# A change to a kernel

A Trainium2 kernel in raw Bass. Each change is traced through the code before it is run; then its result is given, and at the end why.

## The inputs

From the reference program:

~~~python
kernel_name = 'mk_seq_preln_d1_jaxref_r8_d3a063'
~~~

The reference program's inputs, by name, type and shape:

~~~text
L0_attn_hidden_states: float32 [16, 256, 128]
L0_attn_attn_norm_w: float32 [128]
L0_attn_Wq: float32 [128, 64]
L0_attn_Wk: float32 [128, 64]
L0_attn_Wv: float32 [128, 128]
L0_attn_Wg: float32 [128, 128]
L0_attn_Wgk1: float32 [128, 16]
L0_attn_Wgk2: float32 [16, 64]
L0_attn_bgk2: float32 [64]
L0_attn_gnorm_w: float32 [32]
L0_attn_Wo: float32 [128, 128]
L0_attn_mlp_norm_w: float32 [128]
L0_attn_W_gate: float32 [128, 352]
L0_attn_W_up: float32 [128, 352]
L0_attn_W_down: float32 [352, 128]
L0_ffn_ew: float32 [6, 3]
L0_ffn_act_w: float32 [6]
L0_ffn_We: float32 [20, 128, 128]
L0_ffn_be: float32 [20, 128]
L0_ffn_Wq: float32 [6, 128, 128]
L0_ffn_Wk: float32 [6, 128, 128]
L0_ffn_Wv: float32 [6, 128, 128]
L0_ffn_Wo: float32 [6, 128, 128]
L0_ffn_ln_g: float32 [128]
L0_ffn_ln_b: float32 [128]
~~~

## The kernel

This version passes the check below. Parts that the changes do not touch are left out, as marked.

~~~python
from contextlib import ExitStack
import numpy as np
import concourse.bass as bass
from concourse import mybir
ALU = mybir.AluOpType
ACT = mybir.ActivationFunctionType
AX_X = mybir.AxisListType.X
F32 = mybir.dt.float32
F32R = mybir.dt.float32r
BF16 = mybir.dt.bfloat16
U32 = mybir.dt.uint32
P = 128
D = 128
BATCH, T = 16, 256
TILES = BATCH * T // P
# ... lines 16 to 20 left out
MLP = 352
MT = 3
MROWS = [128, 128, MLP - 256]
TPI = 4
TOK = TPI * P
ITERS = TILES // TPI
BPI = TOK // T
NODES, MAX_PREV, EDGES = 6, 5, 20
H, DH = 8, 16
PAIRS = H // 2
KT = T // P
# ... lines 32 to 36 left out
JH = H // 2
HALF = P // 2
PARTS = 3
KROWS = PARTS * DH
MROW = 3
MCOLS = 2 * MROW * JH
UNITS = 8
S_AT, M_AT, X_AT, D_AT, Z_AT, W_AT = 2, 3, 4, 5, 6, 7
STACKS = 5
VALS = 3
# ... lines 47 to 52 stand in the diff
    for c in range(NODES):
        n = min(c + 1, MAX_PREV)
        s = c - n
        out.append(dict(e=(at + n - 1, at, at + n // 2), src=(c - 1, s, s + n // 2)))
        at += n
# ... lines 58 to 65 stand in the diff
    def at(self, n):
        return n * self.events + self.place
C_ID, C_CUM, C_MASK, C_MEAN, C_HEAD, C_STATE, C_SIGN, C_END = 0, 128, 256, 768, 896, 900, 1028, 1029
def constants():
    c = np.zeros((P, C_END), np.float32)
# ... lines 71 to 81 left out
def build(nc, a, consts, out):
    ds = bass.ds
    with ExitStack() as ctx:
# ... lines 85 to 88 left out
        bank = [ctx.enter_context(nc.psum_tensor(f"bank{n}", [P, 512], F32)) for n in range(8)]
        def quads(n):
            return bank[n][:, :].rearrange("p (t d) -> p t d", t=4)
        cst = sb("cst", [P, C_END])
        ident = cst[:, C_ID:C_ID + P]
# ... lines 94 to 100 left out
        xT = sb("xT", [P, TILES * P])
# ... lines 102 to 104 left out
        wgu = sb("wgu", [P, 2, MLP])
        wd = sb("wd", [P, MT, D])
# ... lines 107 to 132 left out
            def carve(*dims, rows=P):
                n = int(np.prod(dims))
                v = region[0:rows, at[0]:at[0] + n]
                at[0] += n
                assert at[0] <= UW, at[0]
                if len(dims) == 2:
                    v = v.rearrange("p (a b) -> p a b", a=dims[0])
                elif len(dims) == 3:
                    v = v.rearrange("p (a b c) -> p a b c", a=dims[0], b=dims[1])
                return v
            return carve, at
        carve, used = carver()
# ... lines 145 to 147 left out
        hT = carve(TOK)
# ... lines 149 to 151 left out
        eb = carve(TOK)
        qke = carve(TOK)
        qe, ke = qke[0:QK, :], qke[QK:2 * QK, :]
        qbd = carve(GH, TOK)[QK:2 * QK]
        vsb = carve(TPI, D)
        sg = carve(TOK)
        keT = carve(TPI, QK)
        am = carve(TPI, GH * P)
        kvs = carve(BPI, 3, D, rows=QK)
        osb = carve(TOK)
        sq = carve(TOK)
        later = used[0]
# ... lines 164 to 170 stand in the diff
        until = used[0]
        bst = carve(TPI, 6)
        mv = carve(2, TPI)
        sm = carve(3, TPI)
# ... lines 175 to 190 stand in the diff
        wgk1 = carve(RANK)
        wgk1T = carve(P, rows=RANK)
        wgk2 = carve(QK, rows=RANK)
        assert used[0] <= until
        wqkv_raw = xT[:, 0:3 * NODES * D].rearrange("p (j c n) -> p j c n", j=3, c=NODES)
        wo_raw = xT[:, 18 * D:24 * D].rearrange("p (c n) -> p c n", c=NODES)
        weT = xT[:, 24 * D:30 * D].rearrange("p (b n) -> p b n", b=2)
        be_rows = xT[0:EDGES, 30 * D:31 * D]
# ... lines 199 to 201 left out
        carve, used = carver()
# ... lines 203 to 212 left out
        fve = carve(KT)
        fr = carve(KT)
        frt = carve(3, KT)
        node = carve(LIVE, NODES - 1, T)
        used[0] = max(used[0], first_end)
# ... lines 218 to 223 stand in the diff
            one, events = sem(name), events.split()
            return {e: Event(one, k + 1, len(events)) for k, e in enumerate(events)}
        L = names("x_first x_half x_in const_in wa_in gk_in wo_in mlp_in cols_in nodew_in scal_in ln_in")
        S = names("wa_ok we_t we_c fold_ps fold_ok be_c "
                  "bias_w am0 eps_ok one_ok ones_ok heads_ok scaled_ok prep_d")
        A = names("xn_ok h_ok hT_ps hT_ok z_ps b_ps eb_ok qkp_ps qke_ok qbd_ok "
                  "v_ps v_ok g_ps eg_ok sg_ok keT_ps keT_ok kv_ps am_ok "
                  "n_ok nT_ps nT_ok gate_ps up_ps eg2_ok si_ok hid_ok y_ps res_ok x1_ok xn2_ok "
                  "xT_ps xT_ok t1_ok xa_ok")
        B = names("qk_ps v_ps2 qk_ok hi_ok lo_ok vals_ok s_ps max_ok mhi_ok mrest_ok mmid_ok mlo_ok mt_ps mt_ok x_ps exp_ok pv_ok "
# ... lines 234 to 236 left out
        A.update(chain("ln2", "bn2 sm2 sd2 mv2 ve3_ok r3l r3a r3b r3c rstd3_ok"))
# ... lines 238 to 253 left out
        def slots(eng, body, prepare={}):
# ... lines 255 to 258 left out
            with eng.Fori(3, ITERS - 1) as n:
                body(n + 1, n, n - 1, n - 2)
            for n in range(ITERS - 1, ITERS + 2):
                body(*(m if m < ITERS else None for m in (n + 1, n, n - 1, n - 2)))
# ... lines 263 to 277 left out
        def node_slots(body):
            for t in range(EARLY, STEPS + W_AT):
                body(*stages(t))
        def stages(t):
            return (t, *(at_slot(t, n) for n in (0, S_AT, M_AT, X_AT, D_AT, Z_AT, W_AT)))
# ... lines 283 to 291 left out
        def final_norm(eng, z):
# ... lines 293 to 295 left out
            eng.tensor_scalar(fve, fag[:, :, 1], 1.0, FFN_LN_EPS, ALU.mult, ALU.add).then_inc(B["fve_ok"].sem, 1)
        def final_root(eng, z):
# ... lines 298 to 307 left out
            eng.tensor_tensor(fr, frt[:, 0, :], frt[:, 1, :], ALU.add).then_inc(B["fr_ok"].sem, 1)
            eng.wait_ge(B["fr_ok"].sem, B["fr_ok"].at(f))
            eng.tensor_tensor(fmean, fmean, fr, ALU.mult).then_inc(B["fnb_ok"].sem, 1)
        def final_scale(eng, w):
            f = w.f
            tiles = xall[:, ds(f * KT, KT), :]
# ... lines 314 to 316 left out
            eng.tensor_tensor(fyn, fyn, lng[:, 1:2, :].to_broadcast([P, KT, D]), ALU.add).then_inc(B["fb_ok"].sem, 1)
            eng.wait_ge(B["fb_ok"].sem, B["fb_ok"].at(f))
            eng.tensor_tensor(tiles, fyn, tiles, ALU.add).then_inc(B["out_ok"], 1)
        block = ctx.enter_context(nc.Block())
        @block.sync
        def _(sp):
# ... lines 323 to 333 left out
            sp.dma_start(wgu[:, 0, :], a["L0_attn_W_gate"]).then_inc(L["mlp_in"], 16)
            sp.dma_start(wgu[:, 1, :], a["L0_attn_W_up"]).then_inc(L["mlp_in"], 16)
            sp.dma_start(wd[:, 0:2, :], a["L0_attn_W_down"][0:256, :].rearrange("(m p) d -> p m d", p=P)).then_inc(L["mlp_in"], 16)
            sp.dma_start(wd[0:MROWS[2], 2, :], a["L0_attn_W_down"][256:MLP, :]).then_inc(L["mlp_in"], 16)
# ... lines 338 to 344 left out
            def stack(a):
# ... lines 346 to 348 left out
                for blk, (k, q) in enumerate(((K_HI, Q_HI), (K_HI, Q_LO), (K_LO, Q_HI))):
# ... lines 350 to 353 left out
                    for s in range(2):
                        to = HALF * s + DH * blk
                        sp.dma_start(st[r][to:to + DH, :, :].bitcast(F32),
                                     hl[a.n % 2][HALF * s:HALF * s + HALF, k:q + 1:q - k, :].bitcast(F32))\
                            .then_inc(stacked[r], 16)
            def maxima_rows(m):
# ... lines 360 to 365 left out
                for s in range(2):
                    of = s * MROW * JH
                    sp.dma_start(mst[m.n % 2][HALF * s:HALF * s + MROW, :, :], mrows[m.n % 2][of:of + MROW * JH, :]).then_inc(m_in[m.n % 2], 16)
            def phase(t, a, s, m, x, d, z, w):
                if m is not None:
                    maxima_rows(m)
                if a is not None:
                    stack(a)
            for t in range(EARLY):
                phase(*stages(t))
            node_slots(phase)
# ... lines 377 to 380 left out
        def _(pool):
# ... lines 382 to 392 left out
            pool.tensor_copy(identb[:, :], ident).then_inc(S["ones_ok"], 1)
            def first(f, i, k, j):
# ... lines 395 to 403 left out
                if k is not None:
                    pool.wait_ge(A["rstd2_ok"].sem, A["rstd2_ok"].at(k))
                    pool.tensor_tensor(nn, x2, rr2.unsqueeze(2).to_broadcast([P, TPI, D]), ALU.mult).then_inc(A["n_ok"], 1)
                if k is not None:
                    tiles = xall[:, ds(TPI * k, TPI), :]
                    pool.tensor_tensor(tiles, x2, tiles, ALU.add).then_inc(A["res_ok"], 1)
            def split(a):
                to = hl[a.n % 2]
# ... lines 412 to 415 left out
                pool.tensor_tensor(to[:, 0::2, :], qk[a.n % 2], one_col[:, :].unsqueeze(2).to_broadcast([P, 2, T]), ALU.mult)\
                    .then_inc(B["hi_ok"], 1)
                pool.wait_ge(B["hi_ok"], a.n + 1)
                pool.tensor_tensor(to[:, 1::2, :], qk[a.n % 2], to[:, 0::2, :].bitcast(F32), ALU.subtract)\
# ... lines 420 to 457 left out
            slots(pool, first, {-1: stack_heads, 0: scale_outputs, ITERS - 1: value_ones})
            def phase(t, a, s, m, x, d, z, w):
                if m is not None:
                    split_maxima(m)
                if w is not None and w.last and w.n < STEPS - 1:
                    final_scale(pool, w)
                    pool.wait_ge(B["out_ok"], w.f + 1)
                    pool.dma_start(out_d[w.f], xall[:, w.f * KT:w.f * KT + KT, :]).then_inc(B["out_stored"], 16)
                here = z is not None and z.last and z.n < STEPS - 1
                if here:
                    final_norm(pool, z)
                    final_root(pool, z)
                if a is not None:
                    split(a)
            pool.wait_ge(L["ln_in"], 32)
            for t in range(EARLY):
                phase(*stages(t))
            node_slots(phase)
            pool.wait_ge(B["out_stored"], 16 * (BATCH - 1))
        @block.scalar
        def _(act):
# ... lines 479 to 482 left out
            act.activation(wgk1T, bank[6][0:RANK, 0:P], ACT.Copy).then_inc(S["gk1_c"].sem, 1)
            act.preload_act_table_set(LOGS)
            def first(f, i, k, j):
                if i is not None:
                    act.wait_ge(A["qke_ok"], i + 1)
                    for h in range(GH):
                        n = act.activation(qbd[:, h, :], qe, ACT.Copy, scale=head_mask[:, h:h + 1])
                    n.then_inc(A["qbd_ok"], 1)
                    act.wait_ge(A["keT_ps"], i + 1)
                    act.activation(keT, bank[2][:, 0:TPI * QK].rearrange("p (t k) -> p t k", t=TPI), ACT.Copy).then_inc(A["keT_ok"], 1)
                if k is not None:
                    act.wait_ge(A["x2_ok"].sem, A["x2_ok"].at(k))
                    for t in range(TPI):
                        n = act.activation(nn[:, t, :], x2[:, t, :], ACT.Square, accum_out=ss[:, t:t + 1])
                    n.then_inc(A["ss_ok"].sem, 1)
                    inverse_root(ve2, rr2, k, "ve2_ok", "r2l", "r2a")
                    if f is None and i is None:
                        phase(*stages(0))
                if f is not None:
                    inverse_root(ve, rr, f, "ve_ok", "rl", "ra")
                if isinstance(i, int) and i == 1:
                    transposed_weights()
                if j is not None:
                    gate_tanh(j, 0)
                    gate_tanh(j, 1)
                    if f is None and i is None and k is None:
                        phase(*stages(2))
                if i is not None:
                    act.wait_ge(A["g_ps"], i + 1)
                    act.activation(sg, bank[0][:, :], ACT.Tanh, scale=0.5).then_inc(A["eg_ok"], 1)
                if j is not None:
                    gate_tanh(j, 2)
                if k is not None:
                    act.wait_ge(A["nT_ps"], k + 1)
                    if j is not None:
                        act.wait_ge(A["up_ps"], j * MT + MT)
                    act.activation(nT, bank[5][:, :], ACT.Copy).then_inc(A["nT_ok"], 1)
# ... lines 520 to 526 stand in the diff
                    act.wait_ge(A["e_ok"].sem, A["e_ok"].at(f))
                    act.activation(za, za, ACT.Ln, bias=1.0).then_inc(A["l_ok"].sem, 1)
                if i is not None:
                    act.wait_ge(A["o_ps"].sem, A["o_ps"].at(i))
                    act.activation(osb, bank[0][:, :], ACT.Copy).then_inc(A["o_ok"].sem, 1)
# ... lines 532 to 539 stand in the diff
                    act.wait_ge(A["ms_ps"].sem, A["ms_ps"].at(i))
                    act.activation(sq, bank[5][:, :], ACT.Ln, bias=eps_col[:, 0:1]).then_inc(A["msl_ok"].sem, 1)
                    act.wait_ge(A["msl_ok"].sem, A["msl_ok"].at(i))
                    act.activation(sq, sq, ACT.Exp, scale=-0.5).then_inc(A["rstd_ok"].sem, 1)
                if f is not None:
                    act.wait_ge(A["b_ps"], f + 1)
                    act.activation(eb, bank[1][:, :], ACT.Exp, scale=sign_col).then_inc(A["eb_ok"], 1)
# ... lines 547 to 553 stand in the diff
                act.wait_ge(sems[log].sem, sems[log].at(n))
                act.activation(r, r, ACT.Exp, scale=-0.5).then_inc(sems[done].sem, 1)
            def copy_qk(a):
                act.wait_ge(B["qk_ps"], a.n + 1)
                old = at_slot(a.n, 2)
                if old is not None:
# ... lines 560 to 573 stand in the diff
                for c in range(NODES):
                    act.wait_ge(S["we_t"], c + 1)
                    if c >= 2:
                        act.wait_ge(S["fold_ps"], c - 1)
                    act.activation(weT[:, c % 2, :], bank[6 + c % 2][:, 0:3 * D], ACT.Copy).then_inc(S["we_c"], 1)
            def exps(x, k):
                g, kt = unit(k)
                for e in range(2):
# ... lines 582 to 585 left out
                    to = probT[x.n % 2][:, kt * H:kt * H + H, :].rearrange("p (j s) q -> p j s q", s=2)[:, 2 * g:2 * g + 2, e, :]
                    act.activation(to, x_bank(x, k, e)[:, :].rearrange("p (j q) -> p j q", j=2), ACT.Exp).then_inc(B["exp_ok"], 1)
# ... lines 588 to 591 left out
            def copy_vals(m):
# ... lines 593 to 596 left out
                act.activation(v[:, :, :, 0:DH], bank[IN][:, 0:T].rearrange("p (k h d) -> p k h d", k=KT, h=H), ACT.Copy).then_inc(B["vals_ok"], 1)
            def copy_ctxT(d):
                act.wait_ge(B["ctxT_ps"].sem, B["ctxT_ps"].at(d.n))
                act.activation(ctxT, bank[OUT][:, 0:T], ACT.Copy).then_inc(B["ctxT_ok"].sem, 1)
            def final_rows(z):
# ... lines 602 to 604 left out
                for t in range(KT):
                    n = act.activation(fyn[:, t, :], fy[:, t, :], ACT.Identity, scale=fr[:, t:t + 1], bias=fmean[:, t:t + 1])
                n.then_inc(B["fyn_ok"].sem, 1)
            def phase(t, a, s, m, x, d, z, w):
                if z is not None and not z.last:
# ... lines 610 to 616 stand in the diff
                    copy_qk(a)
                if x is not None:
                    exps(x, 2)
                if d is not None:
                    copy_ctxT(d)
                if m is not None:
                    copy_vals(m)
                if x is not None:
                    exps(x, 3)
                if z is not None and z.last:
                    final_rows(z)
            slots(act, first)
            act.preload_act_table_set(LOGS)
            node_slots(phase)
        @block.vector
        def _(dve):
            def scale_q(c):
                return scal[:, 3 * c:3 * c + 1]
            def first(f, i, k, j):
# ... lines 636 to 643 left out
                if k is not None:
# ... lines 645 to 648 left out
                    dve.tensor_tensor(x2, quads(5), xn, ALU.add).then_inc(A["x2_ok"].sem, 1)
                if f is not None:
                    if i is None:
                        dve.wait_ge(L["x_first"], 16)
                    elif isinstance(f, int) and f < ITERS // 2:
# ... lines 654 to 656 left out
                    for t in range(TPI):
                        n = dve.bn_stats(bst[:, t, :], xall[:, ds(TPI * f + t, 1), :])
# ... lines 659 to 661 left out
                    dve.tensor_scalar(ve[:, 0, :], mv[:, 1, :], LN_EPS, None, ALU.add)
                    dve.tensor_scalar(ve[:, 1, :], mv[:, 1, :], 1.0 + RMS_EPS, RMS_EPS * LN_EPS, ALU.mult, ALU.add).then_inc(A["ve_ok"].sem, 1)
                if k is not None:
                    dve.wait_ge(A["ss_ok"].sem, A["ss_ok"].at(k))
                    dve.tensor_scalar(ve2, ss, 1.0 / D, RMS_EPS, ALU.mult, ALU.add).then_inc(A["ve2_ok"].sem, 1)
                    newton(dve, ve2, rr2, rt2, k, "r2a", "r2b", "r2c", "rstd2_ok")
                if f is not None:
# ... lines 669 to 675 left out
                    for t in range(TPI):
                        n = dve.tensor_scalar(hh[:, t, :], xall[:, ds(TPI * f + t, 1), :].squeeze(1), mv[:, 0, t:t + 1], rr[:, 1, t:t + 1],
# ... lines 678 to 681 left out
                if isinstance(i, int) and i == 0:
                    dve.wait_ge(L["wo_in"], 16)
                    dve.tensor_scalar(wo[:, :], wo[:, :], cols[:, 2:3], 0.5, ALU.mult, ALU.mult)
                if isinstance(i, int) and i == 1:
                    scale_weights()
                if j is not None:
                    silu_gate(j, 0)
                    silu_gate(j, 1)
                    if f is None and i is None and k is None:
                        maxes(stages(2)[2], 0)
                        maxes(stages(2)[2], 1)
# ... lines 693 to 704 left out
                if j is not None:
                    silu_gate(j, 2)
                    times_up(j, 2)
                    if f is None and i is None and k is None:
                        maxes(stages(2)[2], 2)
                        maxes(stages(2)[2], 3)
                if i is not None:
                    for c, (got, did) in ((1, ("kvs_ok", "s2_ok")), (2, ("s2_ok", "s3_ok"))):
                        dve.wait_ge(A[got].sem, A[got].at(i))
                        for bb in range(BPI):
                            n = dve.scalar_tensor_tensor(kvs[:, bb, c, :], kvs[:, bb, c - 1, :], ends(bb, c), kvs[:, bb, c, :],
                                                         ALU.mult, ALU.add)
                        n.then_inc(A[did].sem, 1)
                    dve.wait_ge(A["eg_ok"], i + 1)
                    dve.scalar_tensor_tensor(sg, sg, 1.0, bank[0][:, :], ALU.add, ALU.mult).then_inc(A["sg_ok"], 1)
                if i is not None:
                    scores(i, 2)
# ... lines 722 to 727 stand in the diff
                    dve.tensor_tensor(zb, zps, bgk[:, :].unsqueeze(1).to_broadcast([P, TPI, QK]), ALU.add).then_inc(A["zb_ok"].sem, 1)
                    dve.wait_ge(A["zb_ok"].sem, A["zb_ok"].at(f))
                    dve.scalar_tensor_tensor(za, zb, -1.0, zb, ALU.mult, ALU.min).then_inc(A["za_ok"].sem, 1)
                if j is not None:
                    x1_moments(j)
# ... lines 733 to 737 left out
                if j is not None:
                    x1_norm(j)
            def moments(stats, mv, t, n, got, first, second, done, A=A):
                dve.wait_ge(A[got].sem, A[got].at(n))
                dve.tensor_tensor(t[:, 0, :], stats[:, :, 1], stats[:, :, 4], ALU.add)
                dve.tensor_tensor(t[:, 1, :], stats[:, :, 1], stats[:, :, 4], ALU.subtract)
                dve.tensor_tensor(t[:, 2, :], stats[:, :, 2], stats[:, :, 5], ALU.add).then_inc(A[first].sem, 1)
                dve.wait_ge(A[first].sem, A[first].at(n))
# ... lines 746 to 748 left out
                dve.scalar_tensor_tensor(mv[:, 1, :], t[:, 2, :], 1.0 / D, t[:, 1, :], ALU.mult, ALU.add).then_inc(A[done].sem, 1)
            def newton(eng, v, r, t, n, first, second, third, done, A=A):
                eng.wait_ge(A[first].sem, A[first].at(n))
# ... lines 752 to 755 left out
                eng.scalar_tensor_tensor(r, t, 1.5, r, ALU.add, ALU.mult).then_inc(A[done].sem, 1)
            def ends(bb, c):
                at = bb * T + (c + 1) * CHUNK - 1
                return eb[0:QK, at:at + 1]
            def add_mlp(j):
# ... lines 761 to 767 stand in the diff
                    n = dve.bn_stats(st2[:, t, :], xall[:, ds(TPI * j + t, 1), :])
                n.then_inc(A["bn2"].sem, 1)
            def x1_moments(j):
                moments(st2, mv2, sm2, j, "bn2", "sm2", "sd2", "mv2")
                dve.wait_ge(A["mv2"].sem, A["mv2"].at(j))
                dve.tensor_scalar(ve3, mv2[:, 1, :], LN_EPS, None, ALU.add).then_inc(A["ve3_ok"].sem, 1)
            def x1_norm(j):
                newton(dve, ve3, rr3, rt3, j, "r3a", "r3b", "r3c", "rstd3_ok")
                dve.wait_ge(A["rstd3_ok"].sem, A["rstd3_ok"].at(j))
                for t in range(TPI):
                    n = dve.tensor_scalar(x1n[:, t, :], xall[:, ds(TPI * j + t, 1), :].squeeze(1), mv2[:, 0, t:t + 1], rr3[:, t:t + 1],
                                          ALU.subtract, ALU.mult)
                n.then_inc(A["xn2_ok"], 1)
# ... lines 781 to 793 stand in the diff
                dve.copy_predicated(am[:, t, :], causal, bank[[4, 2][t % 2]][:, :]).then_inc(A["am_ok"], 1)
            def scale_first():
                dve.wait_ge(L["cols_in"], 16 * 6)
                dve.wait_ge(L["wa_in"], 64)
# ... lines 798 to 801 left out
            def scale_weights():
                dve.wait_ge(L["mlp_in"], 64)
                dve.tensor_scalar(wgu[:, 0, :], wgu[:, 0, :], cols[:, 1:2], None, ALU.mult)
                dve.tensor_scalar(wgu[:, 1, :], wgu[:, 1, :], cols[:, 1:2], 0.5, ALU.mult, ALU.mult)
# ... lines 806 to 813 left out
            def biases():
# ... lines 815 to 831 left out
                dve.tensor_tensor(bcol[:, :, 2:3], bcol[:, :, 2:3], bprod[:, :, 3:4], ALU.add).then_inc(S["bias_f"].sem, 1)
# ... lines 833 to 837 left out
            def maxes(s, k):
                qt, g = unit(k)
                for e in range(2):
# ... lines 841 to 844 left out
                    to = (qt * 2 + e) * JH + 2 * g
                    dve.tensor_reduce(mx[s.n % 2][:, to:to + 2], s_bank(s, k, e)[:, :].rearrange("p (j k) -> p j k", j=2), AX_X, ALU.max,
# ... lines 847 to 852 left out
            def copy_rows(m):
# ... lines 854 to 857 left out
                dve.tensor_copy(mrows[m.n % 2][:, :], bank[IN][0:MCOLS, 0:P].bitcast(BF16)).then_inc(B["mt_ok"], 1)
# ... lines 859 to 867 left out
            def final_sum(z):
# ... lines 869 to 871 left out
                dve.tensor_tensor(fy, bank[OUT][:, T:2 * T].rearrange("p (t d) -> p t d", t=KT),
                                  nb5[:, :].unsqueeze(1).to_broadcast([P, KT, D]), ALU.add).then_inc(B["fin_read"].sem, 1)
# ... lines 874 to 881 left out
            def phase(t, a, s, m, x, d, z, w):
                if s is not None:
                    maxes(s, 0)
                if z is not None and z.last:
                    final_sum(z)
                    if z.n == STEPS - 1:
                        final_norm(dve, z)
                        final_root(dve, z)
                if w is not None and w.n == STEPS - 1:
                    dve.wait_ge(L["ln_in"], 32)
                    final_scale(dve, w)
                if m is not None:
                    copy_rows(m)
                if d is not None:
                    copy_raw(d)
                if s is not None:
                    maxes(s, 1)
                if d is not None:
                    normalise(d)
# ... lines 901 to 906 stand in the diff
        def _(pe):
            def mm(o, w, x, start=True, stop=True, skip=False):
                return pe.matmul(o, w, x, start=start, stop=stop, skip_group_check=skip)
            pe.wait_ge(L["const_in"], 16)
            pe.wait_ge(L["gk_in"], 48)
            pe.transpose(bank[6][0:RANK, 0:P], wgk1, ident).then_inc(S["gk1_t"].sem, 1)
            pe.wait_ge(S["gk1_c"].sem, S["gk1_c"].at(0))
            mm(bank[6][:, 128:128 + QK], wgk1T, wgk2).then_inc(S["gk_ps"].sem, 1)
            def first(f, i, k, j):
# ... lines 916 to 918 left out
                if k is not None:
                    pe.wait_ge(A["u_ok"].sem, A["u_ok"].at(k))
                    for t in range(TPI):
                        n = mm(bank[5][:, t * P:(t + 1) * P], uu[:, t * P:(t + 1) * P], wo[:, :])
                    n.then_inc(A["at_ps"].sem, 1)
                    if f is None and i is None:
                        project_qk(stages(0)[1])
                if i is not None:
                    pe.wait_ge(A["qke_ok"], i + 1)
                    mm(bank[0][:, :], wa[:, 2 * QK + D:], hT).then_inc(A["g_ps"], 1)
                    for t in range(TPI):
                        n = pe.transpose(bank[2][:, t * QK:(t + 1) * QK], ke[:, t * P:(t + 1) * P], ident[QK:2 * QK, QK:2 * QK])
                    n.then_inc(A["keT_ps"], 1)
                if j is not None:
                    if not (isinstance(j, int) and j == 0):
                        pe.wait_ge(A["xT_ok"], j)
                    gate(j, 1)
                if isinstance(i, int) and i == 1:
                    fold_weights()
                if i is not None:
                    pe.wait_ge(L["const_in"], 16)
                    pe.wait_ge(A["keT_ok"], i + 1)
                    pe.wait_ge(A["v_ok"], i + 1)
                    for odd in range(2):
                        r = CHUNK * odd
                        for bb in range(BPI):
                            for c in range(odd, 3, 2):
                                t = bb * KT + c // 2
                                n = mm(update(bb, c), keT[r:r + CHUNK, t, :], vsb[r:r + CHUNK, t, :])
                        n.then_inc(A["kv_ps"], 1)
# ... lines 949 to 959 stand in the diff
                        scores(stages(2)[2], 1)
                        project_qk(stages(2)[1])
                    for m in range(2):
                        pe.wait_ge(A["si_ok"], j * MT + m + 1)
                        up(j, m)
                    pe.wait_ge(A["hid_ok"], j * MT + 1)
# ... lines 966 to 971 stand in the diff
                        heads_scores(i, t)
                if f is not None:
                    pe.wait_ge(A["h_ok"], f + 1)
                    if k is not None:
                        pe.wait_ge(A["nT_ok"], k + 1)
                    for t in range(TPI):
                        n = pe.transpose(bank[5][:, t * P:(t + 1) * P], hh[:, t, :], ident)
                    n.then_inc(A["hT_ps"], 1)
                if j is not None:
                    if f is None and i is None and k is None:
# ... lines 982 to 989 stand in the diff
                        pe.wait_ge(A["kvs_ok"].sem, A["kvs_ok"].at(i))
                    if i is None:
                        pe.wait_ge(S["wa_ok"], 1)
                    for t in range(TPI):
                        n = mm(bank[1][:, t * QK:(t + 1) * QK], hT[:, t * P:(t + 1) * P], wz[:, :])
                    n.then_inc(A["z_ps"], 1)
                if i is not None:
                    pe.wait_ge(A["sg_ok"], i + 1)
                    pe.wait_ge(A["s3_ok"].sem, A["s3_ok"].at(i))
                    for t in range(TPI):
                        pe.wait_ge(A["am_ok"], TPI * i + t + 1)
                        for h in range(GH):
                            mm(bank[0][DV * h:DV * h + DV, t * P:(t + 1) * P], vsb[:, t, DV * h:DV * h + DV],
                               am[:, t, h * P:(h + 1) * P], stop=False, skip=True)
                        for cc in range(2):
                            c = 2 * (t % KT) + cc
                            if c > 0:
                                at = t * P + cc * CHUNK
                                n = mm(bank[0][:, at:at + CHUNK], kvs[:, t // KT, c - 1, :], qe[:, at:at + CHUNK],
                                       start=False, skip=True)
                    n.then_inc(A["o_ps"].sem, 1)
                if f is not None:
                    mm(bank[2][:, :], wa[:, 0:2 * QK], hT).then_inc(A["qkp_ps"], 1)
                    for t in range(TPI):
                        n = mm(bank[4][:, t * P:(t + 1) * P], hT[:, t * P:(t + 1) * P], wa[:, 2 * QK:2 * QK + D])
                    n.then_inc(A["v_ps"], 1)
                if i is not None:
                    pe.wait_ge(A["sq_ok"].sem, A["sq_ok"].at(i))
                    mm(bank[5][:, :], mean_dv, sq).then_inc(A["ms_ps"].sem, 1)
                if f is not None:
                    pe.wait_ge(A["gl_ok"].sem, A["gl_ok"].at(f))
                    for t in range(TPI):
# ... lines 1022 to 1041 stand in the diff
            def project_qk(a):
                g = GRAPH[a.c]["src"]
                if a.c > 0:
                    pe.wait_ge(B["node_ok"], Step(a.n - LIVE).nodes())
                m = at_slot(a.n, M_AT)
                if a.c == 0:
                    pe.wait_ge(A["xT_ok"], a.f * T // TOK + 1)
                if a.n > 0:
                    pe.wait_ge(B["qk_ok"], a.n)
                if m is not None:
                    pe.wait_ge(B["mt_ok"], m.n + 1)
                    if m.n > 0:
                        pe.wait_ge(B["vals_ok"], m.n)
                mm(bank[IN][:, 0:T], w_fold[:, a.c, 1, :], source(a, g[1]))
                mm(bank[IN][:, T:2 * T], w_fold[:, a.c, 0, :], source(a, g[0])).then_inc(B["qk_ps"], 1)
            def project_v(m, a):
                if a is not None:
                    pe.wait_ge(B["qk_ok"], a.n + 1)
                else:
                    pe.wait_ge(B["mt_ok"], m.n + 1)
                    pe.wait_ge(B["vals_ok"], m.n)
                for kt in range(KT):
                    k = mm(bank[IN][:, kt * P:(kt + 1) * P], source(m, GRAPH[m.c]["src"][2])[:, kt * P:(kt + 1) * P], w_fold[:, m.c, 2, :])
                k.then_inc(B["v_ps2"], 1)
            def heads_scores(i, t):
# ... lines 1067 to 1075 stand in the diff
                pe.wait_ge(L["nodew_in"], 16 * 6)
                pe.transpose(bank[6][:, 3 * D:3 * D + EDGES], be_rows, ident[0:EDGES, 0:EDGES])
                pe.wait_ge(S["heads_ok"], 1)
                for c in range(NODES + 1):
                    if c < NODES:
                        if c >= 2:
                            pe.wait_ge(S["we_c"], c - 1)
                        for j in range(3):
                            k = pe.transpose(bank[6 + c % 2][:, j * D:(j + 1) * D], we_raw[:, GRAPH[c]["e"][j], :], ident)
                        k.then_inc(S["we_t"], 1)
                    if c >= 1:
# ... lines 1087 to 1090 left out
                        for j in range(3):
                            k = mm(bank[3 + b % 2][:, j * D:(j + 1) * D], weT[:, b % 2, j * D:(j + 1) * D], stacked_heads(j, b))
# ... lines 1093 to 1095 left out
            def biases():
                for c in range(NODES):
                    for j in range(3):
                        e = GRAPH[c]["e"][j]
                        k = mm(bank[7][:, 3 * c + j:3 * c + j + 1], stacked_heads(j, c), beT[:, e:e + 1])
                k.then_inc(S["bias_ps"].sem, 1)
                pe.wait_ge(S["bias_c"].sem, S["bias_c"].at(0))
                for c in range(NODES):
                    k = mm(bank[7][:, 64 + c:65 + c], wo_raw[:, c, :], bprod[:, c, 2:3])
                k.then_inc(S["bo_ps"].sem, 1)
            def last_bias():
                pe.wait_ge(S["nb_b"].sem, S["nb_b"].at(0))
                mm(bank[6][:, 256:256 + D], nb5w, ident).then_inc(S["nb_ps"].sem, 1)
                pe.wait_ge(S["prep_d"], 1)
            def scores(s, k):
# ... lines 1111 to 1118 left out
                for n in range(2):
                    for e in range(2):
                        rows, j = slice(HALF * e, HALF * e + KROWS), 2 * g + n
                        i = mm(s_bank(s, k, e)[:, n * T:n * T + T], st[r][rows, j, T + qt * P:T + qt * P + P], st[r][rows, j, 0:T])
                        if n == 1:
                            i.then_inc(B["s_ps"], 1)
            def weights(x, k):
                g, kt = unit(k)
# ... lines 1127 to 1132 stand in the diff
                    if before >= 0:
                        pe.wait_ge(B["exp_ok"], before + 1)
                    mm(x_bank(x, k, e)[:, :].rearrange("p (j q) -> p j q", j=2), ones[rows, :], mst[x.n % 2][rows, 2 * g:2 * g + 2, :], stop=False, skip=True)
                for n in range(2):
                    for e in range(2):
                        rows, j = slice(HALF * e, HALF * e + KROWS), 2 * g + n
                        i = mm(x_bank(x, k, e)[:, n * T:n * T + T], st[r][rows, j, kt * P:kt * P + P], st[r][rows, j, T:2 * T],
# ... lines 1140 to 1142 left out
            def transpose_maxima(m):
                pe.wait_ge(B["mlo_ok"], m.n + 1)
                if m.n > 0:
                    pe.wait_ge(B["vals_ok"], m.n)
                else:
                    pe.wait_ge(B["qk_ok"], M_AT)
                to = bank[IN][0:MCOLS, 0:P].bitcast(BF16)
                for qt in range(KT):
                    k = pe.transpose(to[:, qt * P:qt * P + P], mxp[m.n % 2][:, qt, :, :, :].rearrange("p s a j -> p (s a j)"), identb[:, :])
                k.then_inc(B["mt_ps"], 1)
            def pv(d):
                pe.wait_ge(B["exp_ok"], d.n * UNITS + UNITS)
                pe.wait_ge(B["vals_ok"], d.n + 1)
# ... lines 1156 to 1161 left out
                for g in range(2):
                    for kt in range(KT):
                        for j in range(GCOL):
                            h = g * GCOL + j
                            k = mm(bank[OUT][32 * j:32 * j + 32, g * T:(g + 1) * T], vaug[d.n % VALS][:, kt, VW * h:VW * h + VW],
                                   probT[d.n % 2][:, kt * H + h, :], start=(kt == 0), stop=(kt == KT - 1), skip=True)
                k.then_inc(B["pv_ok"], 1)
            def transpose_raw(d):
                pe.wait_ge(B["raw_ok"].sem, B["raw_ok"].at(d.n))
                for qt in range(KT):
                    for g in range(2):
                        to = (qt * 2 + g) * P
                        k = pe.transpose(bank[OUT][:, to:to + P], raw[:, g * T + qt * P:g * T + (qt + 1) * P], ident)
                k.then_inc(B["rawT_ps"].sem, 1)
            def transpose_ctx(d):
                pe.wait_ge(B["ctxc_ok"].sem, B["ctxc_ok"].at(d.n))
                for qt in range(KT):
                    k = pe.transpose(bank[OUT][:, qt * P:(qt + 1) * P], ctxc[:, qt, :], ident)
                k.then_inc(B["ctxT_ps"].sem, 1)
            def project(d):
                to, prev = bank[OUT], source(d, GRAPH[d.c]["src"][0])
                pe.wait_ge(B["ctxT_ok"].sem, B["ctxT_ok"].at(d.n))
                if not d.last:
                    mm(to[:, T:2 * T], w_res[:, d.c, :], prev, stop=False)
                    mm(to[:, T:2 * T], w_out[:, d.c, :], ctxT, start=False).then_inc(B["node_ps"].sem, 1)
                else:
                    for t in range(KT):
                        r, o = slice(t * P, (t + 1) * P), slice(T + t * P, T + (t + 1) * P)
                        mm(to[:, o], prev[:, r], w_res[:, d.c, :], stop=False)
                        k = mm(to[:, o], ctxT[:, r], w_out[:, d.c, :], start=False)
                    k.then_inc(B["node_ps"].sem, 1)
            def phase(t, a, s, m, x, d, z, w):
                def burst(k):
                    if s is not None:
                        scores(s, k)
# ... lines 1197 to 1204 stand in the diff
                if a is not None:
                    project_qk(a)
                if d is not None:
                    transpose_raw(d)
                burst(2)
                if d is not None:
                    transpose_ctx(d)
                if m is not None:
                    project_v(m, a)
                burst(3)
# ... lines 1215 to 1221 stand in the diff
        'L0_attn_Wgk2', 'L0_attn_bgk2', 'L0_attn_gnorm_w', 'L0_attn_Wo', 'L0_attn_mlp_norm_w', 'L0_attn_W_gate', 'L0_attn_W_up',
        'L0_attn_W_down', 'L0_ffn_ew', 'L0_ffn_act_w', 'L0_ffn_We', 'L0_ffn_be', 'L0_ffn_Wq', 'L0_ffn_Wk', 'L0_ffn_Wv',
        'L0_ffn_Wo', 'L0_ffn_ln_g', 'L0_ffn_ln_b']
def kernel(**inputs):
    import concourse.bacc as _bacc
# ... lines 1227 to 1239 left out
~~~

## The check

Each version is built for the chip and then run in the instruction-level simulator with its race detector on. The run must end, and the outputs must be finite and agree with the reference within bounds. A version can fail by a data race, a semaphore race, a deadlock, NaN or inf, wrong values, a read of memory that it has not written, or a refusal by the build. The simulator fills memory that was never written with NaN and refuses most reads of bytes that still belong to an earlier tile.

## Change 1, to the kernel above

~~~diff
--- before.py
+++ after.py
@@ -47,6 +47,7 @@
 S_RING, X_RING = (0, 1, 2), (4, 5, 6)
 IN, OUT = 3, 7
 EARLY = 3
+TAILS = {8: ITERS - 2, 12: ITERS - 1}
 K_HI, K_LO, Q_HI, Q_LO = range(4)
 def graph():
     out, at = [], 0
@@ -58,8 +59,9 @@
     return out
 GRAPH = graph()
 LOGS = "natural_log_exp_and_others"
-def mlp_bank(m):
-    return 6 + (0, 1, 0, 0, 1, 1, 0, 1)[m]
+def mlp_bank(m, j):
+    first = 4 if isinstance(j, int) and j == ITERS - 1 else 6
+    return first + (0, 1, 0, 0, 1, 1, 0, 1)[m]
 class Event:
     def __init__(self, sem, place, events):
         self.sem, self.place, self.events = sem, place, events
@@ -164,7 +166,6 @@
         uu = carve(TOK)
         x2 = carve(TPI, D)
         nn = carve(TPI, D)
-        x1n = carve(TPI, D)
         nT = carve(TOK)
         eg = carve(2, TOK)
         hid = carve(MT, TOK)
@@ -175,16 +176,10 @@
         ve = carve(2, TPI)
         rr = carve(2, TPI)
         rt = carve(2, TPI)
-        st2 = carve(TPI, 6)
-        mv2 = carve(2, TPI)
-        sm2 = carve(3, TPI)
         ss = carve(TPI)
         ve2 = carve(TPI)
         rr2 = carve(TPI)
         rt2 = carve(TPI)
-        ve3 = carve(TPI)
-        rr3 = carve(TPI)
-        rt3 = carve(TPI)
         first_end = used[0]
         carve, used = carver()
         used[0] = later
@@ -218,6 +213,13 @@
         vaug = [carve(KT, H * VW) for _ in range(VALS)]
         mx = [carve(KT * 2 * JH) for _ in range(2)]
         mrest = carve(KT * 2 * JH)
+        x1n = carve(TPI, D)
+        st2 = carve(TPI, 6)
+        mv2 = carve(2, TPI)
+        sm2 = carve(3, TPI)
+        ve3 = carve(TPI)
+        rr3 = carve(TPI)
+        rt3 = carve(TPI)
         def names(text):
             return {n: sem(n) for n in text.split()}
         def chain(name, events):
@@ -520,7 +522,12 @@
                 if f is not None:
                     act.wait_ge(A["hT_ps"], f + 1)
                     act.activation(hT, bank[5][:, :], ACT.Copy).then_inc(A["hT_ok"], 1)
+                if f is None and i is None and k is not None:
+                    phase(*stages(1))
+                    return
                 act.preload_act_table_set(LOGS)
+                if f is None and i is None:
+                    return
                 if f is not None:
                     act.wait_ge(A["za_ok"].sem, A["za_ok"].at(f))
                     act.activation(za, za, ACT.Exp).then_inc(A["e_ok"].sem, 1)
@@ -532,8 +539,6 @@
                     act.wait_ge(A["o_ok"].sem, A["o_ok"].at(i))
                     act.activation(sq, osb, ACT.Square).then_inc(A["sq_ok"].sem, 1)
                 if j is not None:
-                    if k is not None and f is None and i is None:
-                        phase(*stages(1))
                     inverse_root(ve3, rr3, j, "ve3_ok", "r3l", "r3a")
                 if i is not None:
                     act.wait_ge(S["eps_ok"], 1)
@@ -547,7 +552,7 @@
                     act.wait_ge(A["v_ps"], f + 1)
                     act.activation(vsb, quads(4), ACT.Copy).then_inc(A["v_ok"], 1)
                 if j is not None:
-                    copy_xT(j)
+                    copy_xT(j, mlp_bank(7, j))
             def inverse_root(v, r, n, ready, log, done, sems=A, scale=1.0):
                 act.wait_ge(sems[ready].sem, sems[ready].at(n))
                 act.activation(r, v, ACT.Ln, scale=scale).then_inc(sems[log].sem, 1)
@@ -560,14 +565,14 @@
                     act.wait_ge(B["lo_ok"], old.n + 1)
                 act.activation(qk[a.n % 2][:, 0, :], bank[IN][:, 0:T], ACT.Identity, bias=bcol[:, a.c, 1:2])
                 act.activation(qk[a.n % 2][:, 1, :], bank[IN][:, T:2 * T], ACT.Identity, bias=bcol[:, a.c, 0:1]).then_inc(B["qk_ok"], 1)
-            def copy_xT(j):
+            def copy_xT(j, of):
                 act.wait_ge(A["xT_ps"], j + 1)
-                act.activation(xT[:, ds(j * TOK, TOK)], bank[mlp_bank(7)][:, :], ACT.Copy).then_inc(A["xT_ok"], 1)
+                act.activation(xT[:, ds(j * TOK, TOK)], bank[of][:, :], ACT.Copy).then_inc(A["xT_ok"], 1)
             def gate_tanh(j, m):
                 act.wait_ge(A["gate_ps"], j * MT + m + 1)
                 if m == 2:
                     act.wait_ge(A["hid_ok"], j * MT + m - 1)
-                act.activation(eg[0:MROWS[m], m % 2, :], bank[mlp_bank(m)][0:MROWS[m], :], ACT.Tanh, scale=0.5).then_inc(A["eg2_ok"], 1)
+                act.activation(eg[0:MROWS[m], m % 2, :], bank[mlp_bank(m, j)][0:MROWS[m], :], ACT.Tanh, scale=0.5).then_inc(A["eg2_ok"], 1)
             def transposed_weights():
                 act.wait_ge(S["we_t"], 1)
                 act.activation(beT, bank[6][:, 3 * D:3 * D + EDGES], ACT.Copy).then_inc(S["be_c"], 1)
@@ -610,7 +615,12 @@
                     copy_node(z)
                 if x is not None:
                     exps(x, 0)
+                if t - 2 in TAILS:
+                    copy_xT(TAILS[t - 2], IN)
+                if x is not None:
                     exps(x, 1)
+                if t - 1 in TAILS:
+                    inverse_root(ve3, rr3, TAILS[t - 1], "ve3_ok", "r3l", "r3a")
                 if z is not None and z.last:
                     inverse_root(fve, fr, z.f, "fve_ok", "frl", "fra", B)
                 if a is not None:
@@ -722,6 +732,9 @@
                     scores(i, 3)
                 if j is not None:
                     add_mlp(j)
+                    if f is None and i is None:
+                        return
+                    x1_stats(j)
                 if f is not None:
                     dve.wait_ge(A["z_ps"], f + 1)
                     zps = bank[1][:, 0:TPI * QK].rearrange("p (t k) -> p t k", t=TPI)
@@ -761,7 +774,8 @@
                 dve.wait_ge(A["y_ps"], j + 1)
                 dve.wait_ge(A["res_ok"], j + 1)
                 tiles = xall[:, ds(TPI * j, TPI), :]
-                dve.tensor_tensor(tiles, quads(mlp_bank(6)), tiles, ALU.add).then_inc(A["x1_ok"], 1)
+                dve.tensor_tensor(tiles, quads(mlp_bank(6, j)), tiles, ALU.add).then_inc(A["x1_ok"], 1)
+            def x1_stats(j):
                 dve.wait_ge(L["x_in"], 16)
                 dve.wait_ge(A["x1_ok"], j + 1)
                 for t in range(TPI):
@@ -781,13 +795,13 @@
             def silu_gate(j, m):
                 n = MROWS[m]
                 dve.wait_ge(A["eg2_ok"], j * MT + m + 1)
-                dve.scalar_tensor_tensor(eg[0:n, m % 2, :], eg[0:n, m % 2, :], 1.0, bank[mlp_bank(m)][0:n, :], ALU.add, ALU.mult)\
+                dve.scalar_tensor_tensor(eg[0:n, m % 2, :], eg[0:n, m % 2, :], 1.0, bank[mlp_bank(m, j)][0:n, :], ALU.add, ALU.mult)\
                     .then_inc(A["si_ok"], 1)
             def times_up(j, m):
                 n = MROWS[m]
                 dve.wait_ge(A["up_ps"], j * MT + m + 1)
                 dve.wait_ge(A["si_ok"], j * MT + m + 1)
-                dve.tensor_tensor(hid[0:n, m, :], bank[mlp_bank(MT + m)][0:n, :], eg[0:n, m % 2, :], ALU.mult).then_inc(A["hid_ok"], 1)
+                dve.tensor_tensor(hid[0:n, m, :], bank[mlp_bank(MT + m, j)][0:n, :], eg[0:n, m % 2, :], ALU.mult).then_inc(A["hid_ok"], 1)
             def scores(i, t):
                 dve.wait_ge(S["am0"], 1)
                 dve.wait_ge(a_ps[t], i + 1)
@@ -901,6 +915,11 @@
                 if s is not None:
                     maxes(s, 2)
                     maxes(s, 3)
+                if t in TAILS:
+                    x1_stats(TAILS[t])
+                    x1_moments(TAILS[t])
+                if t - 1 in TAILS:
+                    x1_norm(TAILS[t - 1])
             slots(dve, first, {1: biases, 2: last_bias})
             node_slots(phase)
         @block.tensor
@@ -949,11 +968,8 @@
                     pe.wait_ge(A["qbd_ok"], i + 1)
                     for t in range(2):
                         heads_scores(i, t)
-                if k is not None:
-                    pe.wait_ge(A["n_ok"], k + 1)
-                    for t in range(TPI):
-                        n = pe.transpose(bank[5][:, t * P:(t + 1) * P], nn[:, t, :], ident)
-                    n.then_inc(A["nT_ps"], 1)
+                if k is not None and f is not None or i is not None and k is not None:
+                    transpose_n(k)
                 if j is not None:
                     if f is None and i is None and k is None:
                         scores(stages(2)[2], 0)
@@ -966,6 +982,9 @@
                     gate(j, 2)
                     pe.wait_ge(A["hid_ok"], j * MT + 2)
                     up(j, 2)
+                if k is not None and f is None and i is None:
+                    transpose_n(k)
+                    project_qk(stages(1)[1])
                 if i is not None:
                     for t in range(2, TPI):
                         pe.wait_ge(A["am_ok"], TPI * i + t - 1)
@@ -982,8 +1001,8 @@
                         scores(stages(2)[2], 2)
                         scores(stages(2)[2], 3)
                     mlp_out(j)
-                    if f is None and i is None and k is not None:
-                        project_qk(stages(1)[1])
+                    if f is None and i is None:
+                        return
                 if f is not None:
                     pe.wait_ge(A["hT_ok"], f + 1)
                     if i is not None:
@@ -1022,20 +1041,25 @@
                         n = mm(bank[1][:, t * P:(t + 1) * P], gl[:, t, :], cum)
                     n.then_inc(A["b_ps"], 1)
                 if j is not None:
-                    transpose_x1(j)
+                    transpose_x1(j, mlp_bank(7, j))
+            def transpose_n(k):
+                pe.wait_ge(A["n_ok"], k + 1)
+                for t in range(TPI):
+                    n = pe.transpose(bank[5][:, t * P:(t + 1) * P], nn[:, t, :], ident)
+                n.then_inc(A["nT_ps"], 1)
             def mlp_out(j):
                 pe.wait_ge(A["si_ok"], j * MT + MT)
                 for m in range(MT):
                     if m == MT - 1:
                         pe.wait_ge(A["hid_ok"], j * MT + MT)
                     for t in range(TPI):
-                        n = mm(bank[mlp_bank(6)][:, t * P:(t + 1) * P], hid[0:MROWS[m], m, t * P:(t + 1) * P], wd[0:MROWS[m], m, :],
+                        n = mm(bank[mlp_bank(6, j)][:, t * P:(t + 1) * P], hid[0:MROWS[m], m, t * P:(t + 1) * P], wd[0:MROWS[m], m, :],
                                start=(m == 0 and t == 0), stop=(m == MT - 1), skip=True)
                 n.then_inc(A["y_ps"], 1)
-            def transpose_x1(j):
+            def transpose_x1(j, to):
                 pe.wait_ge(A["xn2_ok"], j + 1)
                 for t in range(TPI):
-                    n = pe.transpose(bank[mlp_bank(7)][:, t * P:(t + 1) * P], x1n[:, t, :], ident)
+                    n = pe.transpose(bank[to][:, t * P:(t + 1) * P], x1n[:, t, :], ident)
                 n.then_inc(A["xT_ps"], 1)
             def source(s, n):
                 return xT[:, s.f * T:s.f * T + T] if n < 0 else node[:, s.lb, n, :]
@@ -1067,9 +1091,9 @@
                 mm(bank[[4, 2][t % 2]][:, :].rearrange("p (h c) -> p h c", h=GH), ke[:, t * P:(t + 1) * P],
                    qbd[:, :, t * P:(t + 1) * P]).then_inc(a_ps[t], 1)
             def gate(j, m):
-                mm(bank[mlp_bank(m)][0:MROWS[m], :], wgu[:, 0, m * P:m * P + MROWS[m]], nT).then_inc(A["gate_ps"], 1)
+                mm(bank[mlp_bank(m, j)][0:MROWS[m], :], wgu[:, 0, m * P:m * P + MROWS[m]], nT).then_inc(A["gate_ps"], 1)
             def up(j, m):
-                mm(bank[mlp_bank(MT + m)][0:MROWS[m], :], wgu[:, 1, m * P:m * P + MROWS[m]], nT).then_inc(A["up_ps"], 1)
+                mm(bank[mlp_bank(MT + m, j)][0:MROWS[m], :], wgu[:, 1, m * P:m * P + MROWS[m]], nT).then_inc(A["up_ps"], 1)
             def stacked_heads(j, c):
                 return wqkv_raw[:, 2, c, :] if j == 2 else wqk[:, j, c, :]
             def fold_weights():
@@ -1127,6 +1151,8 @@
                 r = x.n % STACKS
                 if k == 0:
                     pe.wait_ge(m_in[x.n % 2], 32 * x.uses(2))
+                if x.n == 0 and k == 0:
+                    pe.wait_ge(A["x1_ok"], ITERS)
                 for e in range(2):
                     rows = slice(HALF * e, HALF * e + HALF)
                     before = x.n * UNITS + 2 * k + e - len(X_RING)
@@ -1197,8 +1223,13 @@
                     if x is not None:
                         weights(x, k)
                 burst(0)
+                if t - 2 in TAILS:
+                    pe.wait_ge(B["vals_ok"], m.n)
+                    transpose_x1(TAILS[t - 2], IN)
                 if d is not None:
                     pv(d)
+                if t - 2 in TAILS:
+                    pe.wait_ge(A["xT_ok"], TAILS[t - 2] + 1)
                 if m is not None:
                     transpose_maxima(m)
                 burst(1)
@@ -1215,7 +1246,6 @@
                 if d is not None:
                     project(d)
             slots(pe, first, {1: biases, 2: last_bias})
-            pe.wait_ge(A["xT_ok"], ITERS)
             pe.wait_ge(S["ones_ok"], 4)
             node_slots(phase)
 _INS = ['L0_attn_hidden_states', 'L0_attn_attn_norm_w', 'L0_attn_Wq', 'L0_attn_Wk', 'L0_attn_Wv', 'L0_attn_Wg', 'L0_attn_Wgk1',
~~~

### Trace

1. Hunks in diff order.
- `TAILS = {8: ITERS - 2, 12: ITERS - 1}` added.
- `mlp_bank(m, j)`: banks 4/5 for static j = ITERS-1, otherwise 6/7.
- `x1n`, `st2`, `mv2`, `sm2`, `ve3`, `rr3`, `rt3` leave the first layout and are carved after `mrest`.
- Scalar `first`: phase 1 moved and a return placed after the nT copy; a second return for the last slot; `copy_xT(j, of)`.
- Scalar `phase`: `copy_xT(.., IN)` when t-2 is in TAILS, and `inverse_root(ve3...)` when t-1 is.
- Vector: `add_mlp` split from `x1_stats`, with a return when f and i are None; tail statistics in `phase`.
- Tensor: `transpose_n` factored out and moved for slot n=8; return after `mlp_out`; `transpose_x1(j, to)`; `weights` waits `x1_ok` at ITERS; tails in `phase`; `pe.wait_ge(A["xT_ok"], ITERS)` removed.

2. Constants. TILES = 16*256/128 = 32, ITERS = 32/4 = 8, TOK = 512. TAILS = {8: 6, 12: 7}. The closing slots are `for n in range(ITERS - 1, ITERS + 2)`: n=7 gives (None, 7, 6, 5), n=8 gives (None, None, 7, 6), n=9 gives (None, None, None, 7). So j=5 is the last block run in a slot with i set.

3. Space. The moved buffers take 512+24+8+12+4+4+4 = 568 floats, 2272 bytes per partition. They leave before `first_end` and return after it, because `used[0] = max(used[0], first_end)` precedes `vaug`. Growth is at most 2272 bytes. `until` falls by 512 floats, and the carves after `assert used[0] <= until` are partly left out, as is UW. The totals cannot be formed, so this stays an unproved risk. Is x1n laid over a live first-layout buffer while slots still use it? No: it lies at or above `first_end`.

4. Which scalar instructions now increment `xT_ok`? Only `copy_xT` does: `.then_inc(A["xT_ok"], 1)`. In `first` the call is `copy_xT(j, mlp_bank(7, j))` at the end. For n=2..7 (j=0..5) it is reached, because i is set: six increments. For n=8 the code meets `if f is None and i is None and k is not None: phase(*stages(1)); return`, so j=6 is not copied. For n=9 the next `if f is None and i is None: return` stops j=7. The two remaining increments come from `phase` under `if t - 2 in TAILS`: t=10 for block 6, t=14 for block 7. The early phases 0, 1, 2 have t-2 = -2, -1, 0, none of them in TAILS. Through the whole of `slots` the count therefore reaches 6.

5. The tensor side matches. In slot n=8 it issues `mlp_out(6)` and returns, so `transpose_x1(6, ...)` comes only in `phase` at t=10, inside `node_slots(phase)`, which follows `slots(pe, first, ...)` in program order.

6. Which waits on `xT_ok` were kept? Besides the removed one, there is `project_qk`: for a.c == 0 it needs `a.f * T // TOK + 1`, which is 1 for the first batches and closes with count 6. The other is in tensor `first`, untouched by the diff:
`if not (isinstance(j, int) and j == 0): pe.wait_ge(A["xT_ok"], j)`, then `gate(j, 1)`.
A middle trip: n=5, j=3 needs 3; blocks 0..2 were copied in slots 2..4, so it is met. Slot n=8: j=6 needs 6; blocks 0..5 give exactly 6, so it is met. Slot n=9: j=7 needs 7; the count is 6.

7. Could the seventh increment still arrive while the tensor queue stands there? It needs scalar `copy_xT(6, IN)` at t=10, which first does `act.wait_ge(A["xT_ps"], j + 1)`, that is 7. `xT_ps` reaches 7 only through `transpose_x1(6, IN)`, on the same tensor queue after the blocked wait. That is a cycle inside one queue. The scalar engine meanwhile blocks in slot 9 at `gate_tanh(7, 1)`, which waits `gate_ps` for 7*3+2 = 23, produced by the very `gate(7, 1)` behind the wait. The vector engine then waits for `eg2_ok` 23 in `silu_gate(7, 1)`. A wait is handled in the instruction stream; the reordering that the Trainium skill's TensorE page describes pulls weight loads ahead of matmuls and leaves the matmuls in program order, so it gives no way past it.

8. Could slot 8 stop earlier? Tensor, slot 8: `project_qk(stages(0)[1])` after `at_ps`, `gate(6, 1)`, `gate(6, 2)` and the ups for j=6, then `transpose_n(7)`, then `project_qk(stages(1)[1])`, then `mlp_out(6)`. Scalar: phase 0 copies qk, the tanhs follow, then the wait for `nT_ps` 8 and `up_ps` 21. `up(6, 2)` is issued before `transpose_n(7)`, so both arrive. Phase 1 then waits `qk_ps` 2, issued right after. `mlp_out(6)` needs `hid_ok` 21 from the vector engine, which does not depend on scalar phase 1. Slot 8 closes.

9. Banks for j=7. `gate(7, 1)` writes bank 5, whose former content is the nT transposes of block 7. The scalar copy increments `nT_ok` after reading them. The lines before `gate(j, 1)` holding `gate(j, 0)` are left out, but the gates read nT. Bank 4 last held head scores of block 7, read in slot 7 before the later slots. `weights` at x.n == 0, k == 0 waits `x1_ok` 8 before X_RING (4, 5, 6) takes over bank 4, and `add_mlp(7)` supplies that. The new wait itself is sound.

10. Tail chain, had it been reached. t=8: vector `x1_stats(6)` and `x1_moments(6)`. t=9: scalar `inverse_root` waits `ve3_ok` for block 6, and vector `x1_norm(6)` ends with `xn2_ok` 7. t=10: tensor waits `B["vals_ok"]` at m.n = 7, then transposes into bank 3; the qk copy of t=9 was already waited for in `project_v` through `qk_ok`. Scalar copies after `exps(x, 0)`, whose matmuls are in `burst(0)` before. Tensor waits `xT_ok` 7 before `transpose_maxima` reuses bank 3. At t=14 the same holds with count 8. This chain is consistent; the fault lies only in the older wait met first.

11. Forecast. The stale `pe.wait_ge(A["xT_ok"], j)` at j=7 asks for 7, while only six increments can precede it, on every schedule. The unformed space totals (step 3) rank behind it as merely possible. The expected first failure is a hang in the last slot.

Verdict before the run: it deadlocks (chance of passing: 3 in 100).

### Result

The version deadlocked.

~~~text
DeadlockException: Deadlock detected!
simulate(): machine quiescent with 37 timeline(s) still parked — deadlock:
  core 0 I-10601: parked on SemWait { wait: SyncWait { sync_type: semaphore, id: 158, ant_name: Some("xT_ok"), wait_mode: sem_ge_imm, wait_value: Some(7), wait_reg: None }, receive_overhead_ns: 29 }
  core 0 I-1456: parked on SemWait { wait: SyncWait { sync_type: semaphore, id: 163, ant_name: Some("qk_ok"), wait_mode: sem_ge_imm, wait_value: Some(3), wait_reg: None }, receive_overhead_ns: 35 }
[cut]
~~~

## Trying a fix

Steps 6 and 7 found this: the first printed timeline waits for `xT_ok` 7, the wait before `gate(7, 1)`, while `slots` yields six copies. The other, `qk_ok` 3, likely stands behind it; the list is cut. Bank 5 replaces bank 7 for block 7, so exempting that block suffices.

~~~diff
--- before.py
+++ after.py
@@ -950,5 +950,5 @@
                     n.then_inc(A["keT_ps"], 1)
                 if j is not None:
-                    if not (isinstance(j, int) and j == 0):
+                    if not (isinstance(j, int) and j in (0, ITERS - 1)):
                         pe.wait_ge(A["xT_ok"], j)
                     gate(j, 1)
~~~

The wait protected bank 7 from `gate(j, 1)` while the previous block's xT copy read it. Block 7 uses bank 5, and block 6 keeps its wait for count 6, so nothing loses protection. Later `xT_ok` waits follow the transposes they need. The remaining risks are the left-out wait on `nT_ok` before `gate(j, 0)`, and the tails at t=10 and t=14, which have not yet run. A pass is likely. Chance of passing: 84 in 100.

The patched version passed the check.

The pass confirms that nothing else in the change stops a run in the simulator; the patched version was not run on a chip. The patch cures the fault: the dropped wait guarded bank 7, which block 7 no longer gates into. It gives up no part of the change and adds no order. The forecast's wait on `nT_ok` before `gate(j, 0)` was a guess at left-out lines.

## Why change 1 failed

A queue cannot pass a wait that only its own later work can meet; the rule follows from in-order execution of the queue. Before the change, slot n=8 itself transposed and copied block 6, so the seventh increment preceded the wait in slot n=9. The Trainium skill's "Debugging Trainium Hangs" lists unsatisfiable semaphore waits as a cause of hangs, so a chip would be expected to hang too.

The trace in hindsight. The forecast was right, and steps 4, 6 and 7, which decided it, hold. Step 6 is thin on `project_qk`: it tests only the first batches, where the wait is 1; batches 12 and 13 need 7, batches 14 and 15 need 8, and their step numbers depend on left-out lines. Count 6, with which step 6 closes that wait, meets none of these four; in the patched run the copies in the tails met them. Step 9 places `gate(j, 0)` by guess, since its call is not printed. Step 3's space doubt is settled: the failing version got as far as simulation, so its carve assertions held. The tail order of step 10 ran to the end in the patched version, in the simulator.

To carry over. When a change moves the increments of a semaphore into a later phase, recount every wait on it that stays in the earlier phase, above all at the trips that come after the last increment left there, and ask whether the missing increment depends on work that lies behind that wait on the same queue.
